# Order of the sync engine's DMA queue across the batch boundary: guard rows, fourth-quad rows and low-key load of the next batch against the store of the finished one

A Trainium2 kernel in raw Bass, reviewed for correctness before it was run.

## The reference

~~~python
import numpy as np
import jax
import jax.numpy as jnp
def _softmax(x, axis=-1):
    return jax.nn.softmax(x, axis=axis)
def _gelu(x):
    return jax.nn.gelu(x, approximate=True)
def _silu(x):
    return jax.nn.silu(x)
def _sigmoid(x):
    return jax.nn.sigmoid(x)
def _layernorm(x, axis=-1, eps=1e-05):
    m = jnp.mean(x, axis=axis, keepdims=True)
    v = jnp.var(x, axis=axis, keepdims=True)
    return (x - m) / jnp.sqrt(v + eps)
def _scatter_add(tgt, idx, src, axis=0):
    return tgt.at[idx].add(src)
def _segment_sum(src, seg, n):
    return jax.ops.segment_sum(src, seg, n)
kernel_name = 'mk_recurrent_d1_jaxref_r8_50cd53'
def setup_inputs(seed: int=0):
    np.random.seed(seed)
    _w = jnp.asarray
    def _L0_attn_setup():
        import math
        import jax, jax.numpy as jnp
        import numpy as np
        B, S, D = (4, 256, 128)
        def _complex_proj(x, W, b):
            p = jnp.einsum('bsd,ed->bse', x, W) + b
            p = p.reshape(*x.shape[:-1], x.shape[-1], 2)
            return (p[..., 0], p[..., 1])
        key = jax.random.key(seed)
        ks = jax.random.split(key, 9)
        sd = 1.0 / math.sqrt(D)
        return {'hidden_states': jax.random.normal(ks[0], (B, S, D), jnp.float32), 'Wq': jax.random.normal(ks[1], (2 * D, D), jnp.float32) * sd, 'bq': jax.random.normal(ks[2], (2 * D,), jnp.float32) * 0.01, 'Wk': jax.random.normal(ks[3], (2 * D, D), jnp.float32) * sd, 'bk': jax.random.normal(ks[4], (2 * D,), jnp.float32) * 0.01, 'Wv': jax.random.normal(ks[5], (2 * D, D), jnp.float32) * sd, 'bv': jax.random.normal(ks[6], (2 * D,), jnp.float32) * 0.01, 'Wo': jax.random.normal(ks[7], (D, 2 * D), jnp.float32) * sd, 'bo': jax.random.normal(ks[8], (D,), jnp.float32) * 0.01}
    _L0_attn_in = _L0_attn_setup()
    def _L0_ffn_setup():
        import jax, jax.numpy as jnp
        import numpy as np
        D = 128
        H = 16
        HD = D // H
        E = 32
        ES = 128
        K = 4
        B, S = (2, 128)
        ROPE_BASE = 10000.0
        def _layernorm(x, g, b):
            m = x.mean(-1, keepdims=True)
            v = ((x - m) ** 2).mean(-1, keepdims=True)
            return (x - m) * jax.lax.rsqrt(v + 1e-05) * g + b
        def _forward(src, wq, wk, wv, wp, wo, ln1_g, ln1_b, ln2_g, ln2_b, sel_w, keys, values):
            Bs, Ss, Ds = src.shape
            scale = 1.0 / jnp.sqrt(jnp.array(HD, dtype=src.dtype))
            x = _layernorm(src, ln1_g, ln1_b)
            q = (x @ wq).reshape(Bs, Ss, H, HD)
            k = (x @ wk).reshape(Bs, Ss, H, HD)
            v = (x @ wv).reshape(Bs, Ss, H, HD)
            pos = jnp.arange(Ss - 1, -Ss, -1, dtype=src.dtype)
            inv_freq = 1.0 / ROPE_BASE ** (jnp.arange(0, Ds, 2, dtype=src.dtype) / Ds)
            ang = pos[:, None] * inv_freq[None, :]
            pe = jnp.concatenate([jnp.sin(ang), jnp.cos(ang)], axis=-1)
            p = (pe @ wp).reshape(2 * Ss - 1, H, HD)
            ac = jnp.einsum('bihd,bjhd->bhij', q, k)
            bd_full = jnp.einsum('bihd,phd->bhip', q, p)
            rel = jnp.arange(Ss)[:, None] - jnp.arange(Ss)[None, :] + (Ss - 1)
            bd = bd_full[:, :, jnp.arange(Ss)[:, None], rel]
            att = jax.nn.softmax((ac + bd) * scale, axis=-1)
            attn_out = jnp.einsum('bhij,bjhd->bihd', att, v).reshape(Bs, Ss, Ds) @ wo
            src = src + attn_out
            x2 = _layernorm(src, ln2_g, ln2_b)
            sel = jax.nn.sigmoid(x2 @ sel_w)
            scores, idx = jax.lax.top_k(sel, K)
            gate = (jax.nn.one_hot(idx, E, dtype=sel.dtype) * scores[..., None]).sum(-2)
            h = jax.nn.relu(jnp.einsum('bsd,edh->bseh', x2, keys))
            moe_out = jnp.einsum('bseh,ehd,bse->bsd', h, values, gate)
            return src + moe_out
        key = jax.random.key(seed)
        ks = jax.random.split(key, 10)
        std_scale = np.sqrt(2.0 / 18)
        w_std = std_scale / np.sqrt(D)
        return {'src': jax.random.normal(ks[0], (B, S, D), jnp.float32), 'wq': jax.random.normal(ks[1], (D, H * HD), jnp.float32) * w_std, 'wk': jax.random.normal(ks[2], (D, H * HD), jnp.float32) * w_std, 'wv': jax.random.normal(ks[3], (D, H * HD), jnp.float32) * w_std, 'wp': jax.random.normal(ks[4], (D, H * HD), jnp.float32) * w_std, 'wo': jax.random.normal(ks[5], (H * HD, D), jnp.float32) * w_std, 'ln1_g': jnp.ones((D,), jnp.float32), 'ln1_b': jnp.zeros((D,), jnp.float32), 'ln2_g': jnp.ones((D,), jnp.float32), 'ln2_b': jnp.zeros((D,), jnp.float32), 'sel_w': jax.random.normal(ks[6], (D, E), jnp.float32) / np.sqrt(D), 'keys': jax.random.normal(ks[7], (E, D, ES), jnp.float32) * w_std, 'values': jax.random.normal(ks[8], (E, ES, D), jnp.float32) * (std_scale / np.sqrt(ES))}
    _L0_ffn_in = _L0_ffn_setup()
    _d = {'L0_attn_hidden_states': _L0_attn_in['hidden_states'], 'L0_attn_Wq': _L0_attn_in['Wq'], 'L0_attn_bq': _L0_attn_in['bq'], 'L0_attn_Wk': _L0_attn_in['Wk'], 'L0_attn_bk': _L0_attn_in['bk'], 'L0_attn_Wv': _L0_attn_in['Wv'], 'L0_attn_bv': _L0_attn_in['bv'], 'L0_attn_Wo': _L0_attn_in['Wo'], 'L0_attn_bo': _L0_attn_in['bo'], 'L0_ffn_wq': _L0_ffn_in['wq'], 'L0_ffn_wk': _L0_ffn_in['wk'], 'L0_ffn_wv': _L0_ffn_in['wv'], 'L0_ffn_wp': _L0_ffn_in['wp'], 'L0_ffn_wo': _L0_ffn_in['wo'], 'L0_ffn_ln1_g': _L0_ffn_in['ln1_g'], 'L0_ffn_ln1_b': _L0_ffn_in['ln1_b'], 'L0_ffn_ln2_g': _L0_ffn_in['ln2_g'], 'L0_ffn_ln2_b': _L0_ffn_in['ln2_b'], 'L0_ffn_sel_w': _L0_ffn_in['sel_w'], 'L0_ffn_keys': _L0_ffn_in['keys'], 'L0_ffn_values': _L0_ffn_in['values']}
    _x0 = _d['L0_attn_hidden_states']
    _d['L0_attn_hidden_states'] = jax.random.normal(jax.random.fold_in(jax.random.key(seed), 1), (8, 512, 128), dtype=_x0.dtype)
    del _x0
    return _d
def reference(L0_attn_hidden_states, L0_attn_Wq, L0_attn_bq, L0_attn_Wk, L0_attn_bk, L0_attn_Wv, L0_attn_bv, L0_attn_Wo, L0_attn_bo, L0_ffn_wq, L0_ffn_wk, L0_ffn_wv, L0_ffn_wp, L0_ffn_wo, L0_ffn_ln1_g, L0_ffn_ln1_b, L0_ffn_ln2_g, L0_ffn_ln2_b, L0_ffn_sel_w, L0_ffn_keys, L0_ffn_values):
    def _L0_attn_ref(hidden_states, Wq, bq, Wk, bk, Wv, bv, Wo, bo):
        import math
        import jax, jax.numpy as jnp
        import numpy as np
        B, S, D = (4, 256, 128)
        def _complex_proj(x, W, b):
            p = jnp.einsum('bsd,ed->bse', x, W) + b
            p = p.reshape(*x.shape[:-1], x.shape[-1], 2)
            return (p[..., 0], p[..., 1])
        dim = hidden_states.shape[-1]
        qr, qi = _complex_proj(hidden_states, Wq, bq)
        kr, ki = _complex_proj(hidden_states, Wk, bk)
        vr, vi = _complex_proj(hidden_states, Wv, bv)
        scale = 1.0 / math.sqrt(dim)
        scores = (jnp.einsum('bsd,btd->bst', qr, kr) + jnp.einsum('bsd,btd->bst', qi, ki)) * scale
        w = jax.nn.softmax(scores, axis=-1)
        o_r = jnp.einsum('bst,btd->bsd', w, vr)
        o_i = jnp.einsum('bst,btd->bsd', w, vi)
        out = jnp.stack([o_r, o_i], axis=-1).reshape(*hidden_states.shape[:-1], 2 * dim)
        return jnp.einsum('bse,de->bsd', out, Wo) + bo
    def _L0_ffn_ref(src, wq, wk, wv, wp, wo, ln1_g, ln1_b, ln2_g, ln2_b, sel_w, keys, values):
        import jax, jax.numpy as jnp
        import numpy as np
        D = 128
        H = 16
        HD = D // H
        E = 32
        ES = 128
        K = 4
        B, S = (2, 128)
        ROPE_BASE = 10000.0
        def _layernorm(x, g, b):
            m = x.mean(-1, keepdims=True)
            v = ((x - m) ** 2).mean(-1, keepdims=True)
            return (x - m) * jax.lax.rsqrt(v + 1e-05) * g + b
        def _forward(src, wq, wk, wv, wp, wo, ln1_g, ln1_b, ln2_g, ln2_b, sel_w, keys, values):
            Bs, Ss, Ds = src.shape
            scale = 1.0 / jnp.sqrt(jnp.array(HD, dtype=src.dtype))
            x = _layernorm(src, ln1_g, ln1_b)
            q = (x @ wq).reshape(Bs, Ss, H, HD)
            k = (x @ wk).reshape(Bs, Ss, H, HD)
            v = (x @ wv).reshape(Bs, Ss, H, HD)
            pos = jnp.arange(Ss - 1, -Ss, -1, dtype=src.dtype)
            inv_freq = 1.0 / ROPE_BASE ** (jnp.arange(0, Ds, 2, dtype=src.dtype) / Ds)
            ang = pos[:, None] * inv_freq[None, :]
            pe = jnp.concatenate([jnp.sin(ang), jnp.cos(ang)], axis=-1)
            p = (pe @ wp).reshape(2 * Ss - 1, H, HD)
            ac = jnp.einsum('bihd,bjhd->bhij', q, k)
            bd_full = jnp.einsum('bihd,phd->bhip', q, p)
            rel = jnp.arange(Ss)[:, None] - jnp.arange(Ss)[None, :] + (Ss - 1)
            bd = bd_full[:, :, jnp.arange(Ss)[:, None], rel]
            att = jax.nn.softmax((ac + bd) * scale, axis=-1)
            attn_out = jnp.einsum('bhij,bjhd->bihd', att, v).reshape(Bs, Ss, Ds) @ wo
            src = src + attn_out
            x2 = _layernorm(src, ln2_g, ln2_b)
            sel = jax.nn.sigmoid(x2 @ sel_w)
            scores, idx = jax.lax.top_k(sel, K)
            gate = (jax.nn.one_hot(idx, E, dtype=sel.dtype) * scores[..., None]).sum(-2)
            h = jax.nn.relu(jnp.einsum('bsd,edh->bseh', x2, keys))
            moe_out = jnp.einsum('bseh,ehd,bse->bsd', h, values, gate)
            return src + moe_out
        return _forward(src, wq, wk, wv, wp, wo, ln1_g, ln1_b, ln2_g, ln2_b, sel_w, keys, values)
    x = L0_attn_hidden_states
    xn = _layernorm(x, axis=-1)
    s = _L0_attn_ref(xn, L0_attn_Wq, L0_attn_bq, L0_attn_Wk, L0_attn_bk, L0_attn_Wv, L0_attn_bv, L0_attn_Wo, L0_attn_bo)
    g = _silu(_L0_ffn_ref(xn, L0_ffn_wq, L0_ffn_wk, L0_ffn_wv, L0_ffn_wp, L0_ffn_wo, L0_ffn_ln1_g, L0_ffn_ln1_b, L0_ffn_ln2_g, L0_ffn_ln2_b, L0_ffn_sel_w, L0_ffn_keys, L0_ffn_values))
    x = x + s * g
    return x
_drawn_inputs = setup_inputs
def setup_inputs(seed=0):
    import zlib
    import numpy as np
    out = dict(_drawn_inputs(seed))
    spreads = {'L0_ffn_ln1_g': (1.0, 0.6),
     'L0_ffn_ln1_b': (0.0, 0.8),
     'L0_ffn_ln2_g': (1.0, 0.6),
     'L0_ffn_ln2_b': (0.0, 0.8)}
    factors = {'L0_attn_bq': 8.0,
     'L0_attn_bk': 8.0,
     'L0_attn_bv': 6.788,
     'L0_attn_bo': 8.0,
     'L0_ffn_wq': 8.0,
     'L0_ffn_wk': 8.0,
     'L0_ffn_wv': 8.0,
     'L0_ffn_wp': 8.0,
     'L0_ffn_wo': 8.0,
     'L0_ffn_sel_w': 3.184,
     'L0_ffn_keys': 3.617,
     'L0_ffn_values': 3.003}
    for name, (base, spread) in spreads.items():
        noise = np.random.default_rng([zlib.crc32(name.encode()), seed]).standard_normal(out[name].shape)
        drawn = base * np.exp(spread * noise) if base else spread * noise
        out[name] = jnp.asarray(drawn.astype(out[name].dtype))
    for name, factor in factors.items():
        out[name] = (out[name] * factor).astype(out[name].dtype)
    return out
~~~

## The kernel before

This version deadlocked:

~~~text
DeadlockException: Deadlock detected!
simulate(): machine quiescent with 7 timeline(s) still parked — deadlock:
  core 0 I-4039: parked on SemWait { wait: SyncWait { sync_type: semaphore, id: 128, ant_name: Some("guard_ps"), wait_mode: sem_ge_reg, wait_value: None, wait_reg: Some("DVE_tmp_4036") }, receive_overhead_ns: 7 }
  core 0 I-4041: parked on DeviceAcquire { device: Engine { engine: DVE, component: WAIT_STAGE }, role: OTHER, parts: DeviceParts { mask: 65535, mode: 0 } }
  core 0 I-4486: parked on SemWait { wait: SyncWait { sync_type: semaphore, id: 134, ant_name: Some("score_ps"), wait_mode: sem_ge_reg, wait_value: None, wait_reg: Some("Activation_tmp_4482") }, receive_overhead_ns: 4 }
  core 0 I-5854: parked on SemWait { wait: SyncWait { sync_type: semaphore, id: 124, ant_name: Some("rot_done"), wait_mode: sem_ge_reg, wait_value: None, wait_reg: Some("Pool_tmp_5851") }, receive_overhead_ns: 35 }
  core 0 I-5856: parked on DeviceAcquire { device: Engine { engine: Pool, component: WAIT_STAGE }, role: OTHER, parts: DeviceParts { mask: 65535, mode: 0 } }
  core 0 I-6037: parked on SemWait { wait: SyncWait { sync_type: semaphore, id: 199, ant_name: Some("batch_done"), wait_mode: sem_ge_reg, wait_value: None, wait_reg: Some("SP_tmp_266") }, receive_overhead_ns: 0 }
  core 0 I-809: parked on SemWait { wait: SyncWait { sync_type: semaphore, id: 133, ant_name: Some("row_in"), wait_mode: sem_ge_reg, wait_value: None, wait_reg: Some("PE_tmp_686") }, receive_overhead_ns: 12 }
[cut]
~~~

Parts that the change does not touch are left out, as marked.

~~~python
from contextlib import ExitStack
import concourse.bass as bass
from concourse import mybir
F32 = mybir.dt.float32
FR = mybir.dt.float32r
U32 = mybir.dt.uint32
ALU = mybir.AluOpType
ACT = mybir.ActivationFunctionType
X = mybir.AxisListType.X
P = 128
B, S = 8, 512
T = S // P
H, HD = 16, 8
E, TOPK = 32, 4
NF = 59
RF = 2 * NF
RQ = RF + HD
RK = RQ + 1
QH = 4
NQ = H // QH
CE = S // P
NC = E // CE
USLOTS = 3
PSLOTS = 8
EPS = 1e-5
HEAD_SCALE = float(HD) ** -0.5
MAIN_SCALE = float(P) ** -0.5
SCORE_AT = 11
GUARD_AT = -14
TURN_AT = -20
NT = H * T
NT1 = QH * T
TICKS = SCORE_AT + NT + 10
MAIN_SCORE, MAIN_OUT = 0, 12
STATS1, MEAN1, NORM1, STATS2, MEAN2, NORM2, XN, Z, Y, VM, MG0, QK, MG1, V, MG2 = range(15)
FRONT_AT = {STATS1: 56, MEAN1: 57, NORM1: 58, STATS2: 59, MEAN2: 60, NORM2: 61, XN: 63, Z: 65, Y: 67, VM: 69}
MG3, MAIN_ROW = 1, 4
QUAD_AT = 5
PRE = 6
DENOM, INVERT = 1, (2, 15, 23, 31)
CUT = INVERT[-1] + 1
MULTIPLY, ADD = 13, 14
HCUT = ADD + 1
KEEP = 46
LAG = 3
def position_constants():
# ... lines 47 to 65 left out
    return {
# ... lines 67 to 72 left out
        "c_iota": np.tile(np.arange(E, dtype=f32), (P, TOPK)),
    }
def build(nc, x, Wq, bq, Wk, bk, Wv, bv, Wo, bo, wq, wk, wv, wp, wo, ln1_g, ln1_b, ln2_g, ln2_b,
          sel_w, keys, values, c_span, c_cos, c_sin, c_key, c_ident, c_pick, c_iota, out):
    spill = nc.dram_tensor("spill", (4, P, S), F32, kind="Internal").ap()
    spill_w = nc.dram_tensor("spill_w", (2, P, 2 * RF), F32, kind="Internal").ap()
    low_keys = nc.dram_tensor("low_keys", (P, NC, S), F32, kind="Internal").ap()
    low_vals = nc.dram_tensor("low_vals", (P, NC, S), F32, kind="Internal").ap()
    spill_row = nc.dram_tensor("spill_row", (NQ, QH * T, P), F32, kind="Internal").ap()
    spill_main = nc.dram_tensor("spill_main", (T, P), F32, kind="Internal").ap()
    with ExitStack() as ctx:
        def sb(name, shape, dt=F32):
            return ctx.enter_context(nc.sbuf_tensor(name, shape, dt))
        def ps(name, shape, dt=F32):
            return ctx.enter_context(nc.psum_tensor(name, shape, dt))
        def sem(name):
            return ctx.enter_context(nc.semaphore(name))
# ... lines 90 to 109 left out
        vals_hi = sb("vals_hi", [P, E, P], FR)
        cosT = sb("cosT", [RF, S])
        sinT = sb("sinT", [RF, S])
        pick = sb("pick", [2 * E, E], FR)
        iota = sb("iota", [P, TOPK, E])
        turn_w = sb("turn_w", [P, NQ, 2 * RF], FR)
        xin = sb("xin", [P, T, P])
        xn = sb("xn", [P, T, P])
        zn = sb("zn", [P, T, P])
        stats = sb("stats", [P, T, 6])
        mv = sb("mv", [P, T, 2])
        carrier = sb("carrier", [P, 1])
        rstd = sb("rstd", [P, T])
        var_eps = sb("var_eps", [P, T])
        eps = sb("eps", [P, T])
        minus_half = sb("minus_half", [P, T])
        xnT = sb("xnT", [P, S])
        xfT = sb("xfT", [P, S])
        yT = sb("yT", [P, S])
        vmain = sb("vmain", [P, T, P + 1])
        cmain = sb("cmain", [P, T])
        turn_q = sb("turn_q", [P, NQ, S], FR)
        vhead = sb("vhead", [P, T, H * (HD + 1) + 32])
        u_hi = sb("u_hi", [P, USLOTS, QH, S], FR)
        u_lo = sb("u_lo", [P, USLOTS, QH, S], FR)
        w_hi, w_lo = u_lo[:, 0, 0, 0:2 * RF], u_lo[:, 0, 1, 0:2 * RF]
        def keys_lo(e):
            return u_lo[:, 1, e // CE % QH, e % CE * P:(e % CE + 1) * P]
        def vals_lo(e):
            return u_lo[:, 2, e // CE % QH, e % CE * P:(e % CE + 1) * P]
        vals_low_stage = u_hi[:, 0:2, :, :].rearrange("p u g i -> p (u g) i")
        keys_low_stage = u_lo[:, 1:3, :, :].rearrange("p u g i -> p (u g) i")
        q_hi, q_lo, k_hi, k_lo = (prob[:, 3 + n, :].bitcast(FR) for n in range(4))
        k_hi4 = sb("k_hi4", [P, USLOTS, QH, S], FR)
        k_lo4 = sb("k_lo4", [P, USLOTS, QH, S], FR)
        rowmax = sb("rowmax", [P, 2, QH * T])
        rowmaxT = sb("rowmaxT", [QH * T, 2, P], FR)
        mmax = sb("mmax", [P, 3, T])
        mainrowT = sb("mainrowT", [T, P], FR)
        mainrow = u_hi[0:1, USLOTS - 1, 0, :]
        ones_row = sb("ones_row", [1, P], FR)
        smain = sb("smain", [P, T, P])
        rmain = sb("rmain", [P, T])
        oT = sb("oT", [P, S])
        rhead = sb("rhead", [P, T, QH])
        attn = sb("attn", [P, T, H, HD])
        attnT = oT
        src2 = sb("src2", [P, T, P])
        res = sb("res", [P, T, P])
        x2T = rot_a[:, 0, :]
        sel = sb("sel", [P, T, E])
        selx = sb("selx", [P, T, E])
        top = sb("top", [P, T, 8])
        topi = sb("topi", [P, T, 8], U32)
        topf = sb("topf", [P, T, 8])
        hit = attn[:, :, :, :].rearrange("p t h d -> p (t h d)").rearrange("p (t k e) -> p t k e", t=T, k=TOPK)
        gate = sb("gate", [P, T, E])
        pick32 = gate[0:2 * E, 0, :]
        gateT = sb("gateT", [2 * E, S], FR)
        hid = prob[:, 0:3, :]
        hid_hi = [u_hi[:, 1, n, :] for n in range(3)]
        hid_lo = [u_hi[:, 2, n, :] for n in range(3)]
        x2_hi, x2_lo = u_hi[:, 1, 3, :], u_hi[:, 2, 3, :]
        moeT = oT
        ps_turn = ps("ps_turn", [P, 2, S])
        ps_guard = ps("ps_guard", [P, 2, S])
        ps_score = ps("ps_score", [P, 2, S])
        ps_acc = ps("ps_acc", [P, 2, S])
        acc, mis = ps_acc[:, 0, :], ps_acc[:, 1, :]
        names = ("w_in x_in setup_pe setup_dve w_spilled w_turned dve_order xn_ready z_ready xnT_ps zT_ps xnT_ready "
                 "xfT_ready proj_ps proj_hi proj_done y_ready qk_spilled q_turned kq0 kq1 kq2 kq3 turn_ps rot_done "
                 "u_sum u_hi_done u_lo_done guard_ps max_done maxT_ps maxT_done row_out row_in score_ps exp_done pv_done "
                 "oT_done oTT_ps attn_done mg_ps mmax_done mmaxT_ps mmaxT_done mainrow_out mainrow_in main_done attnT_ps "
                 "attnT_ready wo_ps src2_ready z2T_ps vm_done x2T_ready x2_hi_done x2_lo_done hid_hi_done hid_lo_done keys_in vals_in0 vals_in1 vals_in2 vals_in3 weights_hi weights_lo low_spilled keys_lo_in3 keys_lo_in4 keys_lo_in5 keys_lo_in6 keys_lo_in7 vals_lo_in3 vals_lo_in4 vals_lo_in5 vals_lo_in6 vals_lo_in7 logit_ps logit_ready esel_done gate_ready gateT_ps gateT_hi gateT_done "
                 "hid_ps relu_done gsel_ps hg_done moe_done moeT_ready moeTT_ps fvar_ready fvar_eps frstd_ready bvar_ready bvar_eps brstd_ready final_ready silu_in esig_done batch_done stored half_set x_free scaled multiplied inverted xn_kept memset_done").split()
        s = {n: sem(n) for n in names}
        s_vals_in = [s[f"vals_in{i}"] for i in range(NC // 2)]
        s_kq = [s[f"kq{i}"] for i in range(NQ)]
        per = dict(x_in=16, xn_ready=1, z_ready=1, xnT_ps=1, zT_ps=1, xnT_ready=1, xfT_ready=1,
                   proj_ps=6, proj_hi=2, proj_done=3, y_ready=1, qk_spilled=64, q_turned=16 * 12, kq=64,
                   turn_ps=2 * H, rot_done=2 * H, u_sum=H, u_hi_done=H, u_lo_done=H, guard_ps=NT, max_done=NT,
                   maxT_ps=NQ, maxT_done=NQ, row_in=16 * NQ, row_out=16 * NQ, mainrow_out=16, score_ps=NT + T, exp_done=NT + T, pv_done=NQ * T + T,
                   oT_done=NQ, oTT_ps=NQ, attn_done=NQ, mg_ps=T, mmax_done=T + 1, mmaxT_ps=1, mmaxT_done=1,
                   mainrow_in=16, main_done=1, attnT_ps=1, attnT_ready=1, wo_ps=1, src2_ready=1, z2T_ps=1,
                   x2T_ready=1, x2_hi_done=1, x2_lo_done=1, hid_hi_done=E, hid_lo_done=E, lo_in=16, logit_ps=1, logit_ready=1, esel_done=1, gate_ready=1, gateT_ps=1, gateT_hi=1, gateT_done=1,
                   hid_ps=E, relu_done=E, gsel_ps=E, hg_done=E, moe_done=E, moeT_ready=1, moeTT_ps=1,
                   final_ready=1, fvar_ready=2, fvar_eps=2, frstd_ready=2, bvar_ready=1, bvar_eps=1, brstd_ready=1, vm_done=2, silu_in=1, esig_done=1, batch_done=1, stored=16, x_free=1, inverted=T, scaled=1, multiplied=1, xn_kept=1)
        FLINK, NLINK = 3 + (MAIN_OUT < CUT), 18
        NW = 28 * 16
        block = ctx.enter_context(nc.Block())
        def main_slot(jb):
            return jb
        def guard_bank(n):
            return 1 if n < NT1 else n % 2
        mg_bank = (ps_guard[:, 0, :], ps_guard[:, 1, :], ps_turn[:, 1, :], ps_turn[:, 0, :])
        def bank_of(n):
            return n % 2
        def pslot(n):
            return (n + T) % PSLOTS
        @block.sync
        def _(eng):
            def load(dst, src):
                eng.dma_start(dst, src).then_inc(s["w_in"], 16)
            eng.dma_start(xin[:, :, :], x[0].rearrange("(t p) d -> p t d", p=P)).then_inc(s["x_in"], 16)
            for dst, src in ((WqA, Wq), (WkA, Wk), (WvA, Wv)):
                load(dst[:, :, :], src.rearrange("(c p) d -> p c d", p=P))
            load(WoA, Wo)
            load(ident[:, :], c_ident)
            for n, src in enumerate((bq, bk, bv)):
                for c in range(2):
                    load(biasA[:, n, c:c + 1], src.rearrange("(c p o) -> c p o", c=2, o=1)[c])
            load(bo_row, bo.partition_broadcast(P))
            for dst, src in ((wqF, wq), (wkF, wk), (wvF, wv), (woF, wo), (selF, sel_w)):
                load(dst[:, :], src)
            for n, src in enumerate((ln1_g, ln1_b, ln2_g, ln2_b)):
                load(lnF[:, n:n + 1], src.rearrange("(p o) -> p o", o=1))
            load(wpF, wp)
            load(span, c_span)
            load(cosT[:, :], c_cos)
            load(sinT[:, :], c_sin)
            load(key_table, c_key)
            load(pick32, c_pick)
            load(iota[:, :, :], c_iota.rearrange("p (k e) -> p k e", k=TOPK))
            eng.dma_start(prob[:, :, :].rearrange("p c (e h) -> p (c e) h", h=P), keys.rearrange("e d h -> d e h"))\
                .then_inc(s["keys_in"], 16)
            eng.wait_ge(s["setup_dve"], 6)
            eng.dma_start(spill_w[0], w_hi.bitcast(F32)).then_inc(s["w_spilled"], 16)
            eng.dma_start(spill_w[1], w_lo.bitcast(F32)).then_inc(s["w_spilled"], 16)
            eng.wait_ge(s["w_spilled"], 32)
            for g in range(QH):
                for r, part in enumerate((0, 0, 1)):
                    src = spill_w[part].rearrange("(q g d) n -> g d q n", g=QH, d=HD)[g]
                    eng.dma_start(turn_w[32 * g + HD * r:32 * g + HD * (r + 1), :, :].bitcast(F32), src)\
                       .then_inc(s["w_turned"], 16)
            def low_weights(b):
                for c in range(QH, NC):
                    for done, dst, src, name in (("hid_ps", 1, low_keys, "keys_lo_in"),
                                                 ("moe_done", 2, low_vals, "vals_lo_in")):
                        eng.wait_ge(s[done], b * per[done] + CE * (c - QH + 1))
                        eng.dma_start(u_lo[:, dst, c % QH, :].bitcast(F32), src[:, c, :])\
                            .then_inc(s[f"{name}{c}"], 16)
            def quad_rows(q, parts):
                for dst, part in parts:
                    src = spill[part].rearrange("(q g d) i -> q d g i", g=QH, d=HD)[q]
                    eng.dma_start(dst[RF:RQ, q % USLOTS, :, :].bitcast(F32), src).then_inc(s_kq[q], 16)
            def guard_row(b, q):
                def wait(name, k):
                    eng.wait_ge(s[name], b * per[name] + k)
                wait("maxT_done", q + 1)
                eng.dma_start(spill_row[q], rowmaxT[:, q % 2, :].bitcast(F32)).then_inc(s["row_out"], 16)
                wait("row_out", 16 * (q + 1))
                eng.dma_start(u_hi[RQ:RK, q % USLOTS, :, :].bitcast(F32),
                              spill_row[q].rearrange("(o g t) i -> o g (t i)", o=1, g=QH)).then_inc(s["row_in"], 16)
            def front(b, beside):
                def wait(name, k):
                    eng.wait_ge(s[name], b * per[name] + k)
                wait("proj_done", 2)
                for n, src in enumerate((q_hi, q_lo, k_hi, k_lo)):
                    eng.dma_start(spill[n], src.bitcast(F32)).then_inc(s["qk_spilled"], 16)
                wait("qk_spilled", 64)
                for g in range(QH):
                    for r, part in enumerate((0, 1, 0)):
                        src = spill[part].rearrange("(q g d) i -> g d q i", g=QH, d=HD)[g]
                        eng.dma_start(turn_q[32 * g + HD * r:32 * g + HD * (r + 1), :, :].bitcast(F32), src)\
                           .then_inc(s["q_turned"], 16)
                quad_rows(0, ((u_hi, 0), (u_lo, 1), (k_hi4, 2), (k_lo4, 3)))
                for q in range(1, USLOTS):
                    quad_rows(q, ((k_hi4, 2), (k_lo4, 3)))
                if beside:
                    low_weights(b - 1)
                wait("mmaxT_done", 1)
                eng.dma_start(spill_main, mainrowT[:, :].bitcast(F32)).then_inc(s["mainrow_out"], 16)
                if beside:
                    eng.wait_ge(s["moe_done"], b * per["moe_done"])
                wait("mainrow_out", 16)
                eng.dma_start(mainrow.bitcast(F32), spill_main.rearrange("(o t) i -> o (t i)", o=1))\
                    .then_inc(s["mainrow_in"], 16)
                for q in range(1, USLOTS):
                    quad_rows(q, ((u_hi, 0), (u_lo, 1)))
                guard_row(b, 0)
            def batch(b, more):
                def wait(name, k):
                    eng.wait_ge(s[name], b * per[name] + k)
                guard_row(b, 1)
                wait("score_ps", T + NT1)
                quad_rows(NQ - 1, ((u_hi, 0), (u_lo, 1), (k_hi4, 2), (k_lo4, 3)))
                guard_row(b, 2)
                wait("score_ps", T + 2 * NT1)
                eng.dma_start(u_lo[:, 1, :, :].bitcast(F32), low_keys[:, 0:QH, :])\
                    .then_inc(s[f"keys_lo_in{QH - 1}"], 16)
                if more:
                    wait("x_free", 1)
                    load_x(b + 1)
                guard_row(b, 3)
                wait("score_ps", T + 3 * NT1)
                eng.dma_start(u_lo[:, 2, :, :].bitcast(F32), low_vals[:, 0:QH, :])\
                    .then_inc(s[f"vals_lo_in{QH - 1}"], 16)
                if more:
                    front(b + 1, True)
                else:
                    low_weights(b)
                wait("batch_done", 2)
                eng.dma_start(out[b].rearrange("(t p) d -> p t d", p=P), res[:, :, :]).then_inc(s["stored"], 16)
            def load_x(b):
                eng.dma_start(xin[:, :, :], x[b].rearrange("(t p) d -> p t d", p=P)).then_inc(s["x_in"], 16)
            for c in range(0, NC, 2):
                eng.wait_ge(s["weights_lo"], c + 2)
                eng.dma_start(prob[:, c:c + 2, :].rearrange("p c (e h) -> p (c e) h", h=P),
                              values[CE * c:CE * c + 2 * CE].rearrange("e h d -> h e d"))\
                    .then_inc(s_vals_in[c // 2], 16)
            eng.dma_start(low_keys, keys_low_stage.bitcast(F32)).then_inc(s["low_spilled"], 16)
            eng.wait_ge(s["weights_lo"], 2 * NC)
            eng.dma_start(low_vals, vals_low_stage.bitcast(F32)).then_inc(s["low_spilled"], 16)
            eng.wait_ge(s["low_spilled"], 32)
            front(0, False)
            with eng.Fori(0, B - 1) as b:
                batch(b, True)
            batch(B - 1, False)
            eng.wait_ge(s["stored"], 16 * (B + 1))
        @block.tensor
        def _(eng):
            mm, tr = eng.matmul, eng.transpose
            eng.wait_ge(s["w_in"], NW)
            for c in range(2):
                tr(ps_turn[:, 0, c * P:(c + 1) * P], WoA[:, c * P:(c + 1) * P], ident[:, :])
            tail = mm(ps_turn[:, 1, 0:2 * RF], wpF, span, start=True, stop=True)
            tail.then_inc(s["setup_pe"], 1)
            eng.wait_ge(s["setup_dve"], 1)
            for c in range(2):
                mm(ps_score[:, 0, 0:P], WqA[:, c, :], WkA[:, c, :], start=c == 0, stop=c == 1)
            for c in range(2):
                mm(ps_score[:, 1, 0:P], WvA[:, c, :], WoT[:, c, :], start=c == 0, stop=c == 1)
            for c in range(2):
                mm(ps_guard[:, 0, 0:1], WkA[:, c, :], biasA[:, 0, c:c + 1], start=c == 0, stop=c == 1)
            for c in range(2):
                mm(ps_guard[:, 1, 0:1], WqA[:, c, :], biasA[:, 1, c:c + 1], start=c == 0, stop=c == 1)
            for c in range(2):
                mm(mis[:, 0:1], biasA[:, 0, c:c + 1].to_broadcast([P, P]), biasA[:, 1, c:c + 1],
                   start=c == 0, stop=c == 1)
            for c in range(2):
                tail = mm(acc[:, 0:P], biasA[:, 2, c:c + 1].to_broadcast([P, P]), WoT[:, c, :],
                          start=c == 0, stop=c == 1)
            tail.then_inc(s["setup_pe"], 1)
            eng.wait_ge(s["setup_dve"], 12)
            eng.wait_ge(s["w_turned"], 12 * 16)
            def front(b, at):
                def wait(name, k):
                    eng.wait_ge(s[name], b * per[name] + k)
                if at == XN:
                    wait("xn_ready", 1)
                    for t in range(T):
                        tail = tr(ps_turn[:, 0, t * P:(t + 1) * P], xn[:, t, :], ident[:, :])
                    tail.then_inc(s["xnT_ps"], 1)
                if at == Z:
                    wait("z_ready", 1)
                    for t in range(T):
                        tail = tr(ps_turn[:, 1, t * P:(t + 1) * P], zn[:, t, :], ident[:, :])
                    tail.then_inc(s["zT_ps"], 1)
                if at == Y:
                    wait("xnT_ready", 1)
                    mm(ps_turn[:, 0, :], wqk[:, :], xnT[:, :], start=True, stop=True).then_inc(s["proj_ps"], 1)
                    wait("xfT_ready", 1)
                    values_main(b, 0)
                if at == VM:
                    wait("y_ready", 1)
                    values_main(b, 1)
                if at == QK:
                    wait("vm_done", 2)
                    mm(ps_turn[:, 0, :], wqF[:, :], xfT[:, :], start=True, stop=True).then_inc(s["proj_ps"], 1)
                    mm(ps_turn[:, 1, :], wkF[:, :], xfT[:, :], start=True, stop=True).then_inc(s["proj_ps"], 1)
                if at == V:
                    wait("proj_done", 1)
                    for t in range(T):
                        tail = mm(ps_turn[:, 0, t * P:(t + 1) * P], xfT[:, t * P:(t + 1) * P], wvF[:, :],
                                  start=t == 0, stop=t == T - 1, skip_group_check=True)
                    tail.then_inc(s["proj_ps"], 1)
                if at == MG0:
                    main_guard(b, 0)
                if at == MG1:
                    main_guard(b, 1)
                if at == MG2:
                    wait("proj_done", 2)
                    main_guard(b, 2)
            def main_guard(b, m):
                mm(mg_bank[m], yT[:, m * P:(m + 1) * P], xnT[:, :], start=True, stop=True).then_inc(s["mg_ps"], 1)
            def values_main(b, c):
                for t in range(2 * c, 2 * c + 2):
                    tail = mm(ps_turn[:, 1 - c, (t % 2) * (P + 1):(t % 2 + 1) * (P + 1)],
                              xnT[:, t * P:(t + 1) * P], wvo[:, :], start=t % 2 == 0, stop=t % 2 == 1,
                              skip_group_check=True)
                tail.then_inc(s["proj_ps"], 1)
            def turn(b, h):
                def wait(name, k):
                    eng.wait_ge(s[name], b * per[name] + k)
                g = h % QH
                if h == 0:
                    wait("q_turned", 12 * 16)
                    wait("mmax_done", T)
                if h >= 1:
                    wait("rot_done", 2 * h - 1)
                rows = slice(32 * g, 32 * g + 3 * HD)
                mm(ps_turn[0:RF, 0, :], turn_w[rows, h // QH, 0:RF], turn_q[rows, h // QH, :],
                   start=True, stop=True).then_inc(s["turn_ps"], 1)
                if h >= 1:
                    wait("rot_done", 2 * h)
                mm(ps_turn[0:RF, 1, :], turn_w[rows, h // QH, RF:2 * RF], turn_q[rows, h // QH, :],
                   start=True, stop=True).then_inc(s["turn_ps"], 1)
            def guard(b, n):
                def wait(name, k):
                    eng.wait_ge(s[name], b * per[name] + k)
                h, ib = n // T, n % T
                q, g = h // QH, h % QH
                if ib == 0:
                    wait("u_hi_done", h + 1)
                if n % NT1 == 0:
                    eng.wait_ge(s_kq[q], b * per["kq"] + 64)
                if guard_bank(n) == guard_bank(n - 1) and n >= 1:
                    wait("max_done", n)
                elif n > NT1:
                    wait("max_done", n - 1)
                mm(ps_guard[:, guard_bank(n), :], u_hi[0:RQ, q % USLOTS, g, ib * P:(ib + 1) * P],
                   k_hi4[0:RQ, q % USLOTS, g, :], start=True, stop=True).then_inc(s["guard_ps"], 1)
            def row_max(b, q):
                def wait(name, k):
                    eng.wait_ge(s[name], b * per[name] + k)
                wait("max_done", NT1 * (q + 1))
                if q == 0:
                    wait("mmaxT_done", 1)
                else:
                    wait("maxT_done", q)
                if q == 1:
                    wait("main_done", 1)
                if q >= 2:
                    wait("attn_done", q - 1)
                tr(mis[0:QH * T, 0:P], rowmax[:, q % 2, :], ident[:, :]).then_inc(s["maxT_ps"], 1)
            def beside(b, e):
                def wait(name, k):
                    eng.wait_ge(s[name], b * per[name] + k)
                if e == MG3:
                    wait("proj_done", 3)
                    main_guard(b, 3)
                if e == MAIN_ROW:
                    wait("mmax_done", T + 1)
                    tr(mis[0:T, 0:P], mmax[:, 2, :], ident[:, :]).then_inc(s["mmaxT_ps"], 1)
                p = e - QUAD_AT
                if p >= 0 and p % 4 == 0 and p // 4 < PRE:
                    turn(b, p // 4)
                if 0 <= p - 6 < NT1:
                    guard(b, p - 6)
                if p - 6 == NT1:
                    row_max(b, 0)
            def batch(b, more):
                def wait(name, k):
                    eng.wait_ge(s[name], b * per[name] + k)
                for tick in range(TICKS):
                    if more and tick == FRONT_AT[XN]:
                        wait("rot_done", 2 * H)
                        front(b + 1, XN)
                    for at in (Z, Y, VM):
                        if more and tick == FRONT_AT[at]:
                            front(b + 1, at)
                    m = (tick - MAIN_SCORE)
                    if 0 <= m < 2 * T and m % 2 == 0:
                        jb = m // 2
                        if jb >= 2:
                            wait("exp_done", jb - 1)
                        mm(ps_score[:, jb % 2, :], xnT[:, jb * P:(jb + 1) * P], yT[:, :], start=True, stop=False)
                        if jb == 0:
                            wait("mainrow_in", 16)
                        mm(ps_score[:, jb % 2, :], ones_row[:, :], mainrow, start=False, stop=True)\
                            .then_inc(s["score_ps"], 1)
                    if 2 <= m < 2 * T + 2 and m % 2 == 0:
                        jb = m // 2 - 1
                        wait("exp_done", jb + 1)
                        if jb == 0:
                            wait("final_ready", 1)
                        for ib in range(T):
                            tail = mm(ps_acc[:, ib // 2, (ib % 2) * (P + 1):(ib % 2 + 1) * (P + 1)],
                                      prob[:, main_slot(jb), ib * P:(ib + 1) * P], vmain[:, jb, :],
                                      start=jb == 0 and ib % 2 == 0, stop=jb == T - 1 and ib % 2 == 1,
                                      skip_group_check=True)
                        tail.then_inc(s["pv_done"], 1)
                    if (tick - TURN_AT) % 4 == 0 and PRE <= (tick - TURN_AT) // 4 < H:
                        turn(b, (tick - TURN_AT) // 4)
                    n = tick - SCORE_AT
                    if 0 <= n < NT:
                        q, jb, g = n // 16, n // 4 % 4, n % 4
                        slot = q % USLOTS
                        if n % 16 == 0:
                            wait("u_lo_done", QH * (q + 1))
                            wait("row_in", 16 * (q + 1))
                        wait("exp_done", T + n - 1)
                        ko = slice(jb * P, (jb + 1) * P)
                        o = ps_score[:, bank_of(n), :]
                        mm(o, k_hi4[0:RK, slot, g, ko], u_hi[0:RK, slot, g, :], start=True, stop=False)
                        mm(o, k_hi4[0:RQ, slot, g, ko], u_lo[0:RQ, slot, g, :], start=False, stop=False)
# ... lines 506 to 540 left out
                tail.then_inc(s["attnT_ps"], 1)
                if more:
                    wait("max_done", NT)
                    front(b + 1, MG0)
# ... lines 545 to 548 left out
                tail.then_inc(s["wo_ps"], 1)
                if more:
                    front(b + 1, QK)
                    front(b + 1, MG1)
# ... lines 553 to 579 left out
                hidden(1)
                if more:
                    front(b + 1, V)
                    front(b + 1, MG2)
# ... lines 584 to 587 left out
                wait("gateT_done", 1)
                if more:
                    eng.wait_ge(s["mmax_done"], (b + 1) * per["mmax_done"] + 1)
                for e in range(E + LAG):
                    if more and e < E:
                        beside(b + 1, e)
                    if 2 <= e < E:
# ... lines 595 to 597 left out
                    if e >= LAG:
# ... lines 599 to 609 left out
                        if e < E:
                            gate_row(e)
                if more:
                    eng.wait_ge(s["maxT_done"], (b + 1) * per["maxT_done"] + 1)
                wait("moeT_ready", 1)
# ... lines 615 to 621 left out
            with eng.Fori(0, B - 1) as b:
                batch(b, True)
            batch(B - 1, False)
        @block.vector
        def _(eng):
# ... lines 627 to 746 left out
            def beside(b, e):
# ... lines 748 to 759 left out
                if 0 <= p - 6 < NT1:
                    guard(b, p - 6)
            def step(b, tick, more):
                def wait(name, k):
                    eng.wait_ge(s[name], b * per[name] + k)
                for at in (STATS1, MEAN1, NORM1, STATS2, MEAN2, NORM2, Z, Y, VM):
                    if more and tick == FRONT_AT[at] + (at > NORM2):
                        if at == NORM1:
                            wait("xn_kept", 1)
# ... lines 769 to 796 left out
            def finish(b, tick):
# ... lines 798 to 804 left out
                if tick in INVERT:
                    t = INVERT.index(tick)
                    eng.reciprocal(res[:, t, :], res[:, t, :]).then_inc(s["inverted"], 1)
            def batch(b, more):
                def wait(name, k):
                    eng.wait_ge(s[name], b * per[name] + k)
                links[0], chain[0] = 0, b * NLINK + FLINK
                for tick in range(CUT, TICKS):
                    step(b, tick, more)
                wait("xn_kept", 1)
                wait("wo_ps", 1)
# ... lines 816 to 821 left out
                eng.tensor_scalar(x2T, mis, lnF[:, 2:3], lnF[:, 3:4], ALU.mult, ALU.add)\
                    .then_inc(s["x2T_ready"], 1)
                if more:
                    front(b + 1, QK)
                wait("logit_ps", 1)
                eng.tensor_scalar(selx[:, :, :], acc[:, 0:T * E].rearrange("p (t e) -> p t e", t=T), -87.0, None,
                                ALU.max).then_inc(s["logit_ready"], 1)
                if more:
                    front(b + 1, MG0)
                    front(b + 1, MG1)
# ... lines 832 to 850 left out
                for e in range(E):
                    if more and e == 0:
                        front(b + 1, V)
                        front(b + 1, MG2)
                    if more:
                        beside(b + 1, e)
                    wait("relu_done", e + 1)
# ... lines 858 to 866 left out
                for tick in range(CUT):
                    finish(b, tick)
                    if more:
                        step(b + 1, tick, True)
                assert links[0] == NLINK or not more, links[0]
            for at in range(MG2 + 1):
                front(0, at)
# ... lines 874 to 891 left out
            with eng.Fori(0, B - 1) as b:
                batch(b, True)
            batch(B - 1, False)
        @block.scalar
        def _(eng):
# ... lines 897 to 927 left out
            def beside(b, e):
# ... lines 929 to 936 left out
                if p - 6 == NT1:
                    row_max(b, 0)
            def batch(b, more):
                def wait(name, k):
                    eng.wait_ge(s[name], b * per[name] + k)
                for tick in range(TICKS):
                    for at in (XN, Y):
                        if more and tick == FRONT_AT[at] + 1:
                            front(b + 1, at)
                    if tick == KEEP:
# ... lines 947 to 978 left out
                eng.activation(attnT[:, :], mis, ACT.Copy).then_inc(s["attnT_ready"], 1)
                if more:
                    front(b + 1, QK)
                wait("x2T_ready", 1)
# ... lines 983 to 986 left out
                for e in range(E + 1):
                    if more and e < E:
                        beside(b + 1, e)
                    if e < E:
# ... lines 991 to 1025 left out
            with eng.Fori(0, B - 1) as b:
                batch(b, True)
            batch(B - 1, False)
        @block.gpsimd
        def _(eng):
# ... lines 1031 to 1063 left out
            def head(b, h):
                if PRE <= h + 1 < H:
                    add(b, h + 1)
                low(b, h)
            def batch(b, more):
                def wait(name, k):
                    eng.wait_ge(s[name], b * per[name] + k)
                for h in range(HCUT, H):
                    head(b, h)
                if more:
                    root(b + 1, "f", 1)
                    root(b + 1, "f", 2)
# ... lines 1076 to 1078 left out
                for e in range(E):
                    if more:
                        beside(b + 1, e)
                    wait("hid_hi_done", e + 1)
# ... lines 1083 to 1088 left out
                for h in range(QH, HCUT):
                    if more:
                        head(b + 1, h)
                    if h == MULTIPLY:
# ... lines 1093 to 1105 left out
            with eng.Fori(0, B - 1) as b:
                batch(b, True)
            batch(B - 1, False)
_INS = ['L0_attn_hidden_states', 'L0_attn_Wq', 'L0_attn_bq', 'L0_attn_Wk', 'L0_attn_bk', 'L0_attn_Wv', 'L0_attn_bv',
        'L0_attn_Wo', 'L0_attn_bo', 'L0_ffn_wq', 'L0_ffn_wk', 'L0_ffn_wv', 'L0_ffn_wp', 'L0_ffn_wo', 'L0_ffn_ln1_g',
        'L0_ffn_ln1_b', 'L0_ffn_ln2_g', 'L0_ffn_ln2_b', 'L0_ffn_sel_w', 'L0_ffn_keys', 'L0_ffn_values']
_CONSTS = ["c_span", "c_cos", "c_sin", "c_key", "c_ident", "c_pick", "c_iota"]
def kernel(**inputs):
# ... lines 1114 to 1120 left out
    for name in _INS + _CONSTS:
        a = _np.ascontiguousarray(inputs[name] if name in inputs else tables[name])
        arrays[f"in_{name}_dram"] = a
        args.append(nc.dram_tensor(f"in_{name}_dram", a.shape, _mybir.dt.from_np(a.dtype), kind="ExternalInput").ap())
    args.append(nc.dram_tensor("out_0_dram", (B, S, P), F32, kind="ExternalOutput").ap())
# ... lines 1126 to 1129 left out
~~~

## The change

The end of a batch (reciprocal, multiply, add) now runs inside the first ticks of the next batch. The sync queue therefore must not hold back the next batch's loads while it waits for the finished result. The change gathers guard rows 1 and 2, the rows of the last quad and the first low-key load into `early(b)`. It calls `early(0)` before the loop and `early(b + 1)` right after `front(b + 1, True)`, ahead of the wait on `batch_done` and the output store.

~~~diff
--- before.py
+++ after.py
@@ -286,9 +286,9 @@
                     .then_inc(s["mainrow_in"], 16)
                 for q in range(1, USLOTS):
                     quad_rows(q, ((u_hi, 0), (u_lo, 1)))
                 guard_row(b, 0)
-            def batch(b, more):
+            def early(b):
                 def wait(name, k):
                     eng.wait_ge(s[name], b * per[name] + k)
                 guard_row(b, 1)
                 wait("score_ps", T + NT1)
@@ -296,8 +296,11 @@
                 guard_row(b, 2)
                 wait("score_ps", T + 2 * NT1)
                 eng.dma_start(u_lo[:, 1, :, :].bitcast(F32), low_keys[:, 0:QH, :])\
                     .then_inc(s[f"keys_lo_in{QH - 1}"], 16)
+            def batch(b, more):
+                def wait(name, k):
+                    eng.wait_ge(s[name], b * per[name] + k)
                 if more:
                     wait("x_free", 1)
                     load_x(b + 1)
                 guard_row(b, 3)
@@ -305,8 +308,9 @@
                 eng.dma_start(u_lo[:, 2, :, :].bitcast(F32), low_vals[:, 0:QH, :])\
                     .then_inc(s[f"vals_lo_in{QH - 1}"], 16)
                 if more:
                     front(b + 1, True)
+                    early(b + 1)
                 else:
                     low_weights(b)
                 wait("batch_done", 2)
                 eng.dma_start(out[b].rearrange("(t p) d -> p t d", p=P), res[:, :, :]).then_inc(s["stored"], 16)
@@ -321,8 +325,9 @@
             eng.wait_ge(s["weights_lo"], 2 * NC)
             eng.dma_start(low_vals, vals_low_stage.bitcast(F32)).then_inc(s["low_spilled"], 16)
             eng.wait_ge(s["low_spilled"], 32)
             front(0, False)
+            early(0)
             with eng.Fori(0, B - 1) as b:
                 batch(b, True)
             batch(B - 1, False)
             eng.wait_ge(s["stored"], 16 * (B + 1))
~~~

## The check

The check is the build for the chip, then a run in the instruction-level simulator with its race detector on. The run must end, and the outputs must be finite and agree with the reference within bounds. The ways it can end:

A. it passes
B. a data race: two accesses to the same memory (SBUF, PSUM or DRAM) that nothing orders, a PSUM bank conflict among them
C. a semaphore race: a wait that different increments can meet, or an increment or clear that is not ordered with a wait and can change what the wait sees
D. deadlock or hang: instructions wait on each other for ever, whether the build finds the cycle, the simulator stops, or the run times out
E. NaN or inf turns up in an output or on the way
F. wrong values: finite, but they differ from the reference by more than the check allows
G. a read of memory that was never written or still holds another tile's data, or an access out of bounds
H. the build refuses the kernel: no space, an operand or instruction that the hardware rules do not allow, or a check of the builder such as low-precision accumulation
I. the chip stops the program with an error

## The review, before the run

**The old cycle.** SP was parked on `wait("batch_done", 2)` and PE on `row_in`.
- `front(b + 1)` has already issued guard row 0, so PE stands at n = 16, tick 27, where it needs `row_in` 32.
- Pool finishes batch b at `MULTIPLY` and `ADD`, after `head(b + 1, 13)` and `head(b + 1, 14)`. The latter calls `add(b + 1, 15)`.
- Turn 15 is issued at tick 4·15 − 20 = 40. PE cannot reach it, so the cycle closes.

**New order, counted.** `early(b + 1)` gives `row_in` 32 (tick 27) and 48 (n = 32, tick 43).
- Its last wait is `score_ps` T + 32, met by n = 31 at tick 42.
- The DVE part of batch b ends at `INVERT[-1]` = 31, and turn 15 comes at tick 40. `batch_done(b)` therefore needs nothing that SP issues later.
- Behind the store come `x_free`, `load_x` and guard row 3. Row 3 is needed at n = 48, tick 59. The loaded x is needed at `STATS1`, tick 56.
- `KEEP` on ACT is tick 46. If it waits for `batch_done` or `stored` of the previous batch, both can arrive, because SP needs scores only up to tick 42.

**Inside `early(b + 1)`.**
- Guard row 1 needs `maxT_done` 2. Guard 31 is at tick 17, and `row_max` 1 also waits for `main_done`, tick 12 on DVE. The old run had to pass this point to get stuck at tick 27.
- The quad 3 rows go after score T + 16 (tick 26). The guards that need them start at n = 48, tick 34.
- Guard row 2 needs `max_done` 48 (tick 33) and `attn_done` 1, neither of which depends on the store.

**Trips.** `early(0)` stands before the loop. The loop runs b = 0..6 and calls `early(1)` to `early(7)`. `batch(7, False)` adds guard row 3 and the low values. Each batch therefore gets four `row_in`, one `keys_lo_in3`, one `vals_lo_in3` and 64 on `kq3`, as before. The final `stored` count is unchanged.

**Semaphores with several DMAs.** The Trainium skill's page "DMA: Bandwidth & Descriptors" warns that two transfers in flight on one semaphore can meet a wait early. For `row_in`, row q + 1 is issued only after `row_max(q + 1)`. On PE that stands behind the wait for row q (ticks 18, 34 and 50 against 11, 27 and 43). `row_out` is waited on after every DMA. Both are safe.

**Buffers.**
- `u_lo[:, 1]` takes low keys only after quad 1's scores, and slot 0 takes quad 3 only after quad 0's scores. Relative to `front`, the order of all these DMAs is the old one.
- `low_weights(b)` and the `moe_done` wait still precede `early(b + 1)`.
- Only the store moves. It now reads `res` after tick 42 of the next batch. The next writer should be the sigmoid at that batch's end. The final wait of 16·(B + 1) implies an initial 16, which fits a writer waiting on the previous `stored`. That line is not shown.

**Registers and shapes.** `early` uses the same `b * per + k` form that `front(b + 1, True)` already uses. No shape, dtype or arithmetic changes.

**Least trust.** The elided tail deserves the least: `finish`, and Pool's multiply and add. The stuck run never reached them across a batch boundary.
- `smain` is rewritten at tick 12 while the multiply of the old batch runs near tick 36. This is right only if `scaled` has already consumed the old `smain`; the semaphore's name and count suggest so.
- `src2` must likewise survive until `MULTIPLY`, and wherever the residual x is kept, until `ADD`. `KEEP` at 46 lies after it.
- A missing wait there would show as a race or as wrong values.

Chances: A 0.69, B 0.09, C 0.03, D 0.10, E 0.01, F 0.05, G 0.01, H 0.01, I 0.01.

Forecast: A

## The result

The version passed the check.

## Why

**What held the old version.** The change only reorders the SP queue, so the two runs together decide the question.

- In the old code order, SP met `wait("batch_done", 2)` at the end of `batch(b)`. `guard_row(b + 1, 1)` stood behind it, at the head of the next trip.
- PE, in `batch(b + 1)`, met `wait("row_in", 16 * (q + 1))` for q = 1 at tick 11 + 16 = 27. Turns 12 to 15 stood behind it, at ticks 28 to 40.
- Pool met the `add` calls for later heads first. The old batch's `MULTIPLY` and `ADD` stood behind the heads at h = 13 and h = 14.

So SP waited for the end of the old batch on Pool, Pool for rotations that PE had not started, and PE for a row that SP had not sent. The printed parks match: SP on `batch_done`, PE on `row_in`, Pool on `rot_done`. Row 0 was already sent by `front(b + 1, True)`, so the missing row was row 1.

**Why the new order ends.** `early(b + 1)` stands before the `batch_done` wait. Its last wait, `wait("score_ps", T + 2 * NT1)`, is met by score n = 31 at tick 42. PE has then issued turn 15 (tick 40), and the last `INVERT` is tick 31. The old batch can finish without anything that SP still holds back.

After the store come `load_x` and guard row 3. The row is needed at n = 48, tick 59. The next x is first used at `STATS1`, tick 56.

**Why the transfers stay safe.** Apart from the store, the DMAs keep their old order.

- Quad 3 uses slot 0, and its rows go out after `score_ps` T + 16, when quad 0's scores are done.
- The low keys overwrite `u_lo[:, 1]` only after quad 1's scores.
- `row_in` is shared by the four rows of a batch. The Trainium skill's page "DMA: Bandwidth & Descriptors" says that two DMAs in flight on one semaphore can meet a wait early. Here row q + 1 needs `maxT_done` q + 2. By the review's tick counts, that row maximum comes after PE's wait for row q.

**Why the counts hold.** `early(0)` and the seven `early(b + 1)` calls serve eight batches. The last batch makes no call, because `more` is false.

**Slips that would have broken it (not run).**

- Without `early(0)`, batch 0 never gets row 1, and PE stops at its tick 27.
- With `early(b + 1)` before `front(b + 1, True)`, SP would wait for `maxT_done` 2. PE would stop, at the latest, in batch b's expert loop at e = 5, where `turn(b + 1, 0)` waits for `q_turned`, which `front` supplies, while guards 16 to 31 come only at ticks 2 to 17 of batch b + 1.
- With `early(b + 1)` after `wait("batch_done", 2)`, the old cycle returns.

**Not settled.** Some of the waits around `res`, `smain`, `src2` and the kept x are in lines left out. The pass with the race detector on reports no fault there, but those lines cannot be quoted. No timing is shown, so any gain in speed is open.

## On a chip

No run on a chip is shown. The order that removes the cycle rests on semaphores in the code and not on transfer times, but the simulator pass leaves open whether the waits in the left-out lines suffice on the chip, and what the new order does to speed.

## The review in hindsight

The review was right, and the deciding step was the count under "New order, counted". It set the last wait in `early(b + 1)`, tick 42, against turn 15 at tick 40 and the last `INVERT` at 31. It concluded that "`batch_done(b)` therefore needs nothing that SP issues later". Checking that only the store moves relative to the other DMAs then closed most of the race questions.

One remark goes too far. Of `finish` and Pool's multiply and add, it says "The stuck run never reached them across a batch boundary." For Pool's two steps this follows from the cycle. For `finish` it does not: `finish(b, tick)` runs before `step(b + 1, tick, True)` in each tick, and the first two `INVERT` ticks, 2 and 15, lie well before tick 27, where PE stood. DVE was parked on `guard_ps`, beside PE's guards, so part of `finish` had very probably run already. This made the tail look slightly less tested than it was and did not affect the forecast.

## What to carry to other kernels

When work of one batch is finished inside the next, list what each in-order queue still owes the next batch behind its wait for the old one. Count, in ticks, the last thing the finishing work needs, and put everything it needs ahead of that wait. When part of a loop body moves to the previous trip, check that the first trip gets its own call before the loop and that the last trip makes none. Check also that no wait for part of the transfers on a shared semaphore can pass while one of them and a later transfer are both in flight, because the later transfer's increments can meet the wait early.
